# A change to a kernel

A Trainium2 kernel in raw Bass. Each change is traced through the code before it is run; then its result is given, and at the end why.

## The inputs

From the reference program:

~~~python
kernel_name = 'mk_adj_preln_d4_adj_r2_2b8be6'
~~~

The reference program's inputs, by name, type and shape:

~~~text
x: float32 [4096, 128]
adj: float32 [4096, 4096]
L0_gnn_gat_W: float32 [3, 128, 128]
L0_gnn_gat_a: float32 [3, 256, 1]
L0_gnn_edge_Wih: float32 [384, 128]
L0_gnn_edge_Whh: float32 [384, 128]
L0_gnn_edge_bih: float32 [384]
L0_gnn_edge_bhh: float32 [384]
L0_gnn_node_Wih: float32 [384, 128]
L0_gnn_node_Whh: float32 [384, 128]
L0_gnn_node_bih: float32 [384]
L0_gnn_node_bhh: float32 [384]
L1_gnn_weight: float32 [128, 128]
L1_gnn_bias: float32 [128]
L2_gnn_W: float32 [128, 128]
L2_gnn_attn_src: float32 [1, 128]
L2_gnn_attn_dst: float32 [1, 128]
L3_gnn_evals: float32 [4096]
L3_gnn_t: float32 [1]
~~~

## The kernel

This version passes the check below. Parts that the changes do not touch are left out, as marked.

~~~python
from contextlib import ExitStack, nullcontext
import concourse.bass as bass
from concourse import mybir
F32 = mybir.dt.float32
BF16 = mybir.dt.bfloat16
I32 = mybir.dt.int32
ALU = mybir.AluOpType
ACT = mybir.ActivationFunctionType
AX = mybir.AxisListType
P = 128
N = 4096
C = 128
T = N // P
CH = 512
Q = N // CH
B = CH // P
G = T // B
SLOT = B * CH
HALF = N // 2
HEADS = 3
N_LOADS = 18
FAR = 3e38
BIG = 1e30
FAR_UNIT = 2.0 ** 64
STEEP = 2.0 ** 126
NEAR_UNIT = 2.0 ** -64
TINY = 1e-15
MAXNORM = 1.0 - 1e-5
CLIP = 1.0 - 2.0 ** -23
SLOPE = 0.2
LINKS_3, LINKS_5 = 54, 13
NEG0 = 32
VC = 1 + 3 * 2 * HEADS
class Chain:
    def __init__(self, engine, sem):
        self.engine, self.sem, self.at, self.n = engine, sem, 0, 0
    def __call__(self, instruction):
        self.n += 1
        instruction.then_inc(self.sem, 1)
        self.engine.wait_ge(self.sem, self.at + self.n)
    def also(self, instruction):
        self.n += 1
        instruction.then_inc(self.sem, 1)
    def enter(self, i, per):
        self.kept, self.per = self.at + self.n, per
        self.at, self.n = i * per + self.kept, 0
    def leave(self, times):
        assert self.n == self.per, (self.n, self.per)
        self.at, self.n = self.kept + times * self.per, 0
class Count:
    def __init__(self):
        self.at, self.n = 0, 0
    def __call__(self):
        self.n += 1
        return self.at + self.n
    def enter(self, i, per):
        self.kept, self.per = self.at + self.n, per
        self.at, self.n = i * per + self.kept, 0
    def leave(self, times):
        assert self.n == self.per, (self.n, self.per)
        self.at, self.n = self.kept + times * self.per, 0
def s_flat(s, i):
    return s[:, 3 * i:3 * i + 3, :].rearrange("p a t -> p (a t)")
def build(nc, x, adj, adjT, diag, gatW, gatWT, gata, wih, whh, bih, bhh, w1, bias1, w2, att_s, att_d,
          evals, t_in, ident_in, notI_in, sel_in, out):
    PASS_EDGES, PASS_MAX, PASS_HEADS, PASS_HYP, PASS_GATMAX, PASS_GAT, PASS_SPEC, PASS_BACK = range(8)
    used = [8 * p + 8 * (p > PASS_MAX) for p in range(8)]
    ctx = ExitStack()
    with ctx:
        def sb(name, shape, dt=F32):
            return ctx.enter_context(nc.sbuf_tensor(name, shape, dt))
        def sem(name):
            return ctx.enter_context(nc.semaphore(name))
        banks = [ctx.enter_context(nc.psum_tensor(f"bank{i}", [P, CH], F32)) for i in range(8)]
        arena = sb("arena", [P, 189 * 256])
        def at(kb, *dims, dt=F32):
            n = 1
            for d in dims:
                n *= d
            words = n if dt == F32 else n // 2
            start = int(kb * 256)
            v = arena[:, start:start + words]
            if dt != F32:
                v = v.bitcast(dt)
            if len(dims) == 1:
                return v
            names = "abcd"[:len(dims)]
            return v.rearrange(f"p ({' '.join(names)}) -> p {' '.join(names)}", **dict(zip(names, dims)))
        ring = [at(8 * s, SLOT) for s in range(G)]
        ring_all = at(0, G * SLOT)
        groups = [r.rearrange("p (b i) -> p b i", b=B) for r in ring]
        X = at(64, T, C)
        R = 80
        H = at(R, T, C)
        HT = at(R + 16, N)
        mask_pos = [at(R + 32 + 4 * i, B, CH, dt=BF16) for i in range(2)]
        mask_neg = [at(R + 40 + 4 * i, B, CH, dt=BF16) for i in range(2)]
        ep, dd = at(R + 32, N)[0:4, :], at(R + 50, N)[0:HEADS, :]
        slope_p, slope_m, em = (at(R + 66 + 2 * i, CH) for i in range(3))
        sums = at(R + 72, N)
        gwT = at(R + 88, HEADS * C)
        V, VR = at(R + 90, T, 2 * HEADS), at(R + 91, T, 2 * HEADS)
        V19 = at(R + 92, T, VC, dt=BF16)
        gw = at(R + 104, HEADS * C)
        NM, DEN = at(R + 105.5, 2, T * HEADS), at(R + 106.25, 2, T * HEADS)
        sup_c = at(R + 107, CH)
        rows = at(R + 80, P)[0:HEADS * T, :]
        e_bc = at(R + 32, 2 * HEADS, HALF)
        no_edge, not_positive_edge = (at(R + 80 + 4 * i, HALF, dt=BF16) for i in range(2))
        signed_e = at(R + 88, HALF)
        logits = [at(R + 16, HALF), at(R + 24, HALF), at(R + 96, HALF)]
        hW = at(R + 32, T, HEADS * C)
        hT_pair = [at(R + 30, CH), at(R + 102, CH)]
        probs = [at(R + o, B, CH) for o in (80, 88, 96, 0)]
# ... lines 115 to 122 left out
        TMP = at(R + 48, T, C)
        ACC = at(R + 64, T, C)
        chunk = at(R + 80, CH)
        src_bc = at(R + 16, N)
# ... lines 127 to 141 left out
        U = sb("U", [P, 2 * HEADS])
# ... lines 143 to 152 left out
        flag = sb("flag", [NEG0 + 1, 1])
        flag_i = sb("flag_i", [NEG0 + 1, 1], I32)
        nmx = sb("nmx", [P, G * HEADS])
        nmf = sb("nmf", [P, 3, HEADS * T])
        s = sb("s", [P, 19, T])
        s4 = sb("s4", [P, 13, B])
        bn, mv = sb("bn", [P, B, 6]), sb("mv", [P, B, 2])
        ln = sb("ln", [P, 4, B])
        ones = sb("ones", [P, 1])
        sup_d = nc.dram_tensor("sup_d", (P, CH + N), F32, kind="Internal").ap()
        attT_d = nc.dram_tensor("attT_d", (P, CH + N), F32, kind="Internal").ap()
        hT_d = nc.dram_tensor("hT_d", (P, N), F32, kind="Internal").ap()
        e_d = nc.dram_tensor("e_d", (2 * HEADS, N), F32, kind="Internal").ap()
        nm_d = nc.dram_tensor("nm_d", (HEADS * T, P), F32, kind="Internal").ap()
        gat_d = nc.dram_tensor("gat_d", (3 * T, P), F32, kind="Internal").ap()
        names = """const_loaded hw_turned hw_turn_copied sums_copied support_group_ready first_dst_loaded first_loaded d_broadcast x_added gru_scaled ln_factors squares_ready dve_chain signed_chain plain_chain edges_scaled blocks_cleared edge_cols_copied ln_var ln_sd h_ready tiles_turned turn_copied u_ready v_ready v_copied
            v19_ready masks_ready support_copied support_stored edges_summed edges_ready edges_stored
            edge_cols_turned flag_ready e_broadcast logits_ready logits_used row_max_final den_scaled
            den_ready nm_turned nm_rows_ready nm_stored nm_used hw_ready hw_copied probs_ready probs_free
            heads_ready exponents_ready att_copied gates_done gate_r gate_z gate_n_in gate_n gru_out
            gru_turned x_updated mx_done mx_copied norms_ready norms_rooted tanh_in tanh_out log_in log_out
            tangent_ready chunk_evacuated chunk_turned chunk_stored acc_used gat_cols_turned gat_rows_ready
            gat_rows_stored src_broadcast gat_max_done dst_loaded gat_slope_ready gat_logit_ready
            gat_exp_ready gat_w_ready gat_w_free signs_ready signs_used den_out den_turned exp_in exp_out spec_ready ready_to_store
            out_stored ones_ready hT_stored att_stored diagonal_clear last_head_ready gat_summed no_edge_ready
                       den_summed sums_cleared pool_settled pe_settled act_settled dve_settled""".split()
        S = {n: sem(n) for n in names}
        loaded = [sem(f"tile_loaded{i}") for i in range(G)]
        nm_loaded = [sem(f"nm_loaded{i}") for i in range(2)]
        cells_loaded = [sem(f"cells_loaded{i}") for i in range(Q // 2)]
        x_loaded = [sem(f"x_loaded{i}") for i in range(4)]
# ... lines 184 to 188 left out
        def diagonal_blocks(slot):
            step = CH + P
            return arena[:, slot * SLOT:slot * SLOT + B * step].rearrange("p (b k) -> p b k", k=step)[:, :, 0:P]
        def settle(engine, name):
            engine.sem_inc(S[name], 1)
        block = ctx.enter_context(nc.Block())
        @block.sync
        def _(sp):
            def load(p, i, g, src):
                sp.wait_ge(freed[g], i + (used[p] + 1))
                dst = ring[g] if p == PASS_GATMAX else groups[g]
                sp.dma_start(dst, src).then_inc(loaded[g], 16)
            for k in range(4):
                sp.dma_start(X[:, G * k:G * k + G, :], x_v[:, G * k:G * k + G, :]).then_inc(x_loaded[k], 16)
            for dst, src in ((ident[:], ident_in), (gwT, gatWT), (ga[:], gata), (not_i[:], notI_in)):
                sp.dma_start(dst, src).then_inc(S["first_loaded"], 16)
            for g in range(G):
                sp.sem_inc(freed[g], 1)
# ... lines 207 to 232 left out
        def _(pool):
# ... lines 234 to 252 left out
            for half in range(2):
# ... lines 254 to 259 left out
                for part in (2 * half, 2 * half + 1):
                    with pool.Fori(0, 2) as i:
                        for g in range(G):
                            n = 16 * (used[PASS_MAX] + 4 * part + g // 4 + 1)
                            if part in (0, 3):
                                pool.wait_ge(loaded[g % 4], i * 32 + n)
                                settle(pool, "pool_settled")
                                d = ring_all[:, bass.ds(i * (G * P) + (g % 4 * SLOT + g * P), P)]
                                pool.tensor_tensor(d, d, not_i[:, 7 * P:8 * P], ALU.mult).then_inc(S["blocks_cleared"], 1)
                            pool.wait_ge(loaded[4 + g % 4], i * 32 + n)
                            settle(pool, "pool_settled")
                            d = diagonal_blocks(4 + g % 4)
                            m = not_i[:, bass.ds(i * P + (2 * part + 7 - g) * P, P)].unsqueeze(1).broadcast_to([P, B, P])
                            pool.tensor_tensor(d, d, m, ALU.mult).then_inc(S["support_group_ready"], 1)
                            if g == 4:
                                with pool.If(i) if part == 0 else nullcontext():
# ... lines 276 to 286 left out
            def load_nm(q, i):
                for h in range(HEADS):
                    pool.dma_start(nm_c[i][:, h, :], nm_v[h, bass.ds(q * CH, CH)].partition_broadcast(P))\
                        .then_inc(nm_loaded[i], 16)
            def weigh(q, g):
                k = HEADS * g + HEADS - 1
                pool.wait_ge(S["probs_ready"], q * (G * HEADS) + (k + 1))
                pool.wait_ge(S["diagonal_clear"], q * G + (g + 1))
                settle(pool, "pool_settled")
                pool.tensor_tensor(probs[k % 4], probs[k % 4], groups[g], ALU.mult).then_inc(S["last_head_ready"], 1)
# ... lines 297 to 322 left out
            pool.dma_start(attT_d[:, Q * CH:], att_c).then_inc(S["att_stored"], 16)
            pool.wait_ge(S["support_stored"], 16 * Q)
            for i in range(Q // 2):
                pool.dma_start(supT[:, pieces[i]], sup_d[:, CH + 2 * i * CH:CH + 2 * (i + 1) * CH]).then_inc(cells_loaded[i], 16)
                if i == 0:
                    pool.wait_ge(S["att_stored"], 16 * Q)
                    pool.dma_start(HT[:, pieces[3]], hT_d[:, pieces[3]]).then_inc(cells_loaded[3], 16)
                pool.dma_start(attT[:, pieces[i]], attT_d[:, CH + 2 * i * CH:CH + 2 * (i + 1) * CH]).then_inc(cells_loaded[i], 16)
            for q in range(Q):
                pool.wait_ge(S["gru_scaled"], q + 1)
                x4, scaled4 = X[:, B * q:B * q + B, :], x_add.rearrange("p (b c) -> p b c", b=B)
                pool.tensor_tensor(x4, x4, scaled4, ALU.add).then_inc(S["x_added"], 1)
            pool.wait_ge(S["gat_rows_ready"], 1)
            pool.dma_start(gat_d[0:T, :], rows[0:T, :]).then_inc(S["gat_rows_stored"], 16)
            pool.wait_ge(S["gat_rows_stored"], 16)
            pool.dma_start(src_bc, gat_d[0:T, :].rearrange("t p -> (t p)").partition_broadcast(P))\
                .then_inc(S["src_broadcast"], 16)
            pool.wait_ge(S["gat_rows_ready"], 2)
            pool.dma_start(gat_d[T:3 * T, :], rows[0:2 * T, :]).then_inc(S["gat_rows_stored"], 16)
            pool.wait_ge(S["gat_rows_stored"], 32)
            dst_v = gat_d[T:3 * T, :].rearrange("(h t) p -> h (t p)", h=2)
            for piece, signal in ((slice(0, CH), "first_dst_loaded"), (slice(CH, N), "dst_loaded")):
                for h in range(2):
                    pool.dma_start(dst_all[h][:, piece], dst_v[h, piece].partition_broadcast(P)).then_inc(S[signal], 16)
            def sum_weights(q, first):
                for g in range(1, G):
                    pool.wait_ge(S["gat_w_ready"], q * G + (g + 1))
                    if g > 1:
                        pool.wait_ge(S["gat_summed"], q * (G - 1) + (g - 1))
                    elif not first:
                        pool.wait_ge(S["den_summed"], q)
                    settle(pool, "pool_settled")
                    pool.tensor_tensor(w_sum, gat_p[0] if g == 1 else w_sum, gat_p[g % 4], ALU.add)\
                        .then_inc(S["gat_summed"], 1)
# ... lines 357 to 365 left out
        def _(pe):
            pe.wait_ge(S["first_loaded"], 64)
            pe.wait_ge(S["ones_ready"], 1)
            turned = [0]
            def turn(l):
                for k in range(G):
                    pe.wait_ge(S["h_ready"], G * l + k + 1)
                    if turned[0] >= 2:
                        pe.wait_ge(S["turn_copied"], turned[0] - 1)
                    for b in range(B):
                        last = pe.transpose(banks[turned[0] % 2][:, b * P:(b + 1) * P], H[:, B * k + b, :], ident[:])
                    last.then_inc(S["tiles_turned"], 1)
                    turned[0] += 1
                    yield k
            def project(k, w):
                pe.wait_ge(S["turn_copied"], G + k + 1)
                if k >= 2:
                    pe.wait_ge(S["mx_copied"], k - 1)
                for b in range(B):
                    t = B * k + b
                    last = pe.matmul(banks[2 + k % 2][:, b * P:(b + 1) * P], HT[:, t * P:(t + 1) * P], w,
                                     start=True, stop=True)
                last.then_inc(S["mx_done"], 1)
            def product(p, u, stationary, grows=None):
                def product_chunk(q, grows):
                    for g in range(G):
                        pe.wait_ge(loaded[g], q * 16 + 16 * (used[p] + 1))
                        if grows:
                            pe.wait_ge(grows[0], grows[1] + g + 1)
                        for b in range(B):
                            last = pe.matmul(banks[0][:], stationary[:, B * g + b, :], groups[g][:, b, :],
                                             start=(g == 0 and b == 0), stop=(g == G - 1 and b == B - 1))
                        last.then_inc(freed[g], 1)
                    turn_chunk(q, u)
# ... lines 400 to 403 left out
            def turn_chunk(q, u):
                pe.wait_ge(S["chunk_evacuated"], q + (8 * u + 1))
                for b in range(B):
                    last = pe.transpose(banks[1][:, b * P:(b + 1) * P], chunk[:, b * P:(b + 1) * P], ident[:])
                last.then_inc(S["chunk_turned"], 1)
            for h in range(HEADS):
                last = pe.matmul(banks[4][:, 2 * h:2 * h + 2], gwT[:, h * C:(h + 1) * C], ga[:, 2 * h:2 * h + 2],
                                 start=True, stop=True)
            last.then_inc(S["u_ready"], 1)
            pe.wait_ge(S["u_ready"], 2)
            def edge_values(k):
                pe.wait_ge(S["turn_copied"], k + 1)
                for t in range(B * k, B * k + B):
                    last = pe.matmul(banks[5][:, 6 * t:6 * t + 6], HT[:, t * P:(t + 1) * P], U[:], start=True, stop=True)
                last.then_inc(S["v_ready"], 1)
# ... lines 419 to 435 left out
            def add_parts(q, i):
                part = sums[:, bass.ds(q * CH, CH)]
                pe.matmul(banks[2 * i][0:4, :], sel[:, 0:4], part, start=True, stop=True)
                pe.matmul(banks[2 * i + 1][0:3, :], sel[:, 4:7], part, start=True, stop=True).then_inc(S["edges_summed"], 1)
# ... lines 440 to 465 left out
            def turn_group(k):
                if k >= 2:
                    pe.wait_ge(S["hw_turn_copied"], k - 1)
                for b in range(B):
                    last = pe.transpose(banks[3 + k % 2][:, b * P:(b + 1) * P], H[:, B * k + b, :], ident[:])
                last.then_inc(S["hw_turned"], 1)
# ... lines 472 to 512 left out
            def turn_gru(q):
                pe.wait_ge(S["gru_out"], min(2 * q + 3, 2 * Q))
                for b in range(B):
                    last = pe.transpose(banks[3][:, b * P:(b + 1) * P], so[q % 2][:, b * P:(b + 1) * P], ident[:])
                last.then_inc(S["gru_turned"], 1)
# ... lines 518 to 529 left out
            def turn_normalised(q):
                pe.wait_ge(S["h_ready"], q + (2 * G + 1))
                for b in range(B):
                    last = pe.transpose(banks[5][:, b * P:(b + 1) * P], h4[:, b, :], ident[:])
                last.then_inc(S["tiles_turned"], 1)
            def project_chunk(q):
                pe.wait_ge(S["turn_copied"], q + (2 * G + 1))
                for b in range(B):
                    last = pe.matmul(banks[6][:, b * P:(b + 1) * P], hT4[:, b * P:(b + 1) * P], w2s[:], start=True, stop=True)
                last.then_inc(S["mx_done"], 1)
# ... lines 540 to 582 left out
            def finish(q):
                turn_chunk(q, 1)
                pe.wait_ge(S["den_out"], q + 1)
                settle(pe, "pe_settled")
                for b in range(B):
                    last = pe.transpose(banks[4][:, b:b + 1], den_c[0:1, b * P:(b + 1) * P], ident[0:1, 0:1])
                last.then_inc(S["den_turned"], 1)
# ... lines 590 to 593 left out
            product(PASS_SPEC, 2, H, (S["h_ready"], 3 * G))
            pe.wait_ge(S["chunk_stored"], 3 * Q)
            product(PASS_BACK, 3, M1)
        @block.scalar
        def _(act):
            def root(l, q):
                act.wait_ge(S["ln_var"], q + (G * l + 1))
                act.activation(ln[:, 1, :], ln[:, 0, :], ACT.Sqrt).then_inc(S["ln_sd"], 1)
            def turn_copy(l, k):
                act.wait_ge(S["tiles_turned"], G * l + k + 1)
                act.activation(HT[:, k * CH:(k + 1) * CH], banks[(G * l + k) % 2][:], ACT.Copy)\
                    .then_inc(S["turn_copied"], 1)
            def evacuate(q, p, u):
                act.wait_ge(freed[G - 1], q + (used[p] + 2))
                act.activation(chunk, banks[0][:], ACT.Copy).then_inc(S["chunk_evacuated"], 1)
                act.wait_ge(S["chunk_turned"], q + (8 * u + 1))
            for q in range(Q):
                root(0, q)
                if q == 0:
                    act.wait_ge(S["u_ready"], 1)
                    act.activation(U[:], banks[4][:, 0:6], ACT.Copy).then_inc(S["u_ready"], 1)
                else:
                    turn_copy(0, q - 1)
            turn_copy(0, Q - 1)
            act.wait_ge(S["v_ready"], G)
            act.activation(V.rearrange("p t v -> p (t v)"), banks[5][:, 0:6 * T], ACT.Copy).then_inc(S["v_copied"], 1)
            act.wait_ge(S["sums_cleared"], 1)
            with act.Fori(0, Q) as q:
                act.wait_ge(freed[G - 1], q + 2)
                act.activation(sums[0:VC, bass.ds(q * CH, CH)], banks[3][0:VC, :], ACT.Copy).then_inc(S["sums_copied"], 1)
                act.activation(sums[NEG0:NEG0 + VC, bass.ds(q * CH, CH)], banks[4][NEG0:NEG0 + VC, :], ACT.Copy)\
                    .then_inc(S["sums_copied"], 1)
            roots, tanhs, logs = Count(), Count(), Count()
            def row_root(s_, a, b_):
                act.wait_ge(S["norms_ready"], roots())
                act.activation(s_[:, b_, :], s_[:, a, :], ACT.Sqrt).then_inc(S["norms_rooted"], 1)
            def row_tanh(s_, a, b_):
                act.wait_ge(S["tanh_in"], tanhs())
                act.activation(s_[:, b_, :], s_[:, a, :], ACT.Tanh).then_inc(S["tanh_out"], 1)
            def row_log(s_):
                act.wait_ge(S["log_in"], logs())
                act.activation(s_[:, 11, :], s_[:, 11, :], ACT.Ln).then_inc(S["log_out"], 1)
            row_root(s, 13, 13)
            row_tanh(s, 14, 14)
            for part in range(4):
                with act.Fori(0, 2) as i:
                    for g in range(G):
                        if g % 2 == 0:
                            slot = (g + 1) % 4
                            act.wait_ge(loaded[slot], i * 32 + 16 * (used[PASS_MAX] + 4 * part + (g + 1) // 4 + 1))
                            if part in (0, 3):
                                act.wait_ge(S["blocks_cleared"], i * G + (2 * G * (part // 3) + g + 2))
                            settle(act, "act_settled")
                            act.activation(not_positive_edge, ring[slot], ACT.Relu, bias=ones[:], scale=-STEEP)\
# ... lines 648 to 654 left out
                        if g in (1, 6):
                            with act.If(i) if part == 0 else nullcontext():
                                if g == 1:
                                    act.wait_ge(freed[G - 1], i * 2 + (used[PASS_MAX] + 4 * part + 1))
                                    act.activation(sup_c, banks[2][:], ACT.Copy).then_inc(S["support_copied"], 1)
                                else:
                                    act.wait_ge(S["support_stored"], i * 16 + 2 * part * 16)
                                    settle(act, "act_settled")
            act.wait_ge(freed[G - 1], used[PASS_HEADS] + 1)
            act.activation(sup_c, banks[2][:], ACT.Copy).then_inc(S["support_copied"], 1)
            act.wait_ge(S["row_max_final"], 1)
            act.activation(s_flat(s, 0), s_flat(s, 0), ACT.Exp).then_inc(S["den_scaled"], 1)
# ... lines 667 to 669 left out
            act.wait_ge(S["nm_turned"], 1)
            act.activation(rows[:], banks[0][0:HEADS * T, 0:P], ACT.Copy).then_inc(S["nm_rows_ready"], 1)
            act.wait_ge(S["d_broadcast"], 2 * 16 * HEADS)
            for t in range(T):
                act.wait_ge(S["hw_ready"], t + 1)
                act.activation(hW[:, t, :], banks[1 + t % 2][:, 0:HEADS * C], ACT.Copy).then_inc(S["hw_copied"], 1)
            with act.Fori(0, Q // 2) as qq:
                for i in range(2):
# ... lines 678 to 691 left out
            act.wait_ge(S["probs_free"], Q * G * HEADS + 4)
            act.activation(att_c, banks[1][:], ACT.Copy, scale=1.0 / HEADS).then_inc(S["att_copied"], 1)
            def scale_chunk(q):
                act.wait_ge(S["gru_turned"], q + 1)
                if q:
                    act.wait_ge(S["x_added"], q)
                for b in range(B):
                    last = act.activation(x_add[:, b * C:(b + 1) * C], banks[3][:, b * C:(b + 1) * C], ACT.Copy,
                                          scale=dg[:, B * q + b:B * q + b + 1])
                last.then_inc(S["gru_scaled"], 1)
            def relu_chunk(q):
                act.wait_ge(S["ln_factors"], q + 1)
                for b in range(B):
                    t = B * q + b
                    last = act.activation(H[:, t, :], X[:, t, :], ACT.Relu, bias=ln[:, 2, b:b + 1], scale=ln[:, 1, b:b + 1])
                last.then_inc(S["h_ready"], 1)
                act.wait_ge(S["h_ready"], G + q + 1)
            squared = Count()
            def row_squares(i, rows_of, q):
                n = squared()
                if n > 1:
                    act.wait_ge(S["squares_ready"], n - 1)
                for b in range(B):
                    t = B * q + b
                    last = act.activation(junk[:, b, :], rows_of[:, t, :], ACT.Square, accum_out=s[:, i, t:t + 1])
                last.then_inc(S["squares_ready"], 1)
# ... lines 718 to 742 left out
            def project_copy(k):
                act.wait_ge(S["mx_done"], k + 1)
                act.activation(M1[:, B * k:B * k + B, :].rearrange("p b c -> p (b c)"), banks[2 + k % 2][:], ACT.Copy)\
                    .then_inc(S["mx_copied"], 1)
                act.wait_ge(S["mx_copied"], k + 1)
                row_squares(5, M1, k)
# ... lines 749 to 770 left out
                act.wait_ge(S["tiles_turned"], q + (2 * G + 1))
# ... lines 772 to 795 left out
            def slopes(q, g, first):
                if g >= 4 or not first:
                    act.wait_ge(S["gat_w_free"], q * G + (g - 3))
                    act.wait_ge(S["gat_summed"], q * (G - 1) + (max(g - 4, 1) if g >= 4 else g - 3))
                    settle(act, "act_settled")
                for b in range(B):
                    act.activation(gat_p[g % 4][:, b, :], dst_all[1][:, bass.ds(q * CH, CH)], ACT.Identity, scale=1.0,
                                   bias=s[:, 8, B * g + b:B * g + b + 1]).then_inc(S["gat_slope_ready"], 1)
            def copy_chunk(q):
                act.wait_ge(S["gat_w_free"], q * G + G)
                act.activation(chunk, banks[0][:], ACT.Copy).then_inc(S["chunk_evacuated"], 1)
            def copy_denominators(q):
                act.wait_ge(S["den_summed"], q + 1)
                act.activation(den_c, banks[3][0:1, :], ACT.Copy).then_inc(S["den_out"], 1)
            def store_chunk(q):
                act.wait_ge(S["chunk_turned"], q + (8 + 1))
                act.activation(ACC[:, bass.ds(q * B, B), :].rearrange("p b c -> p (b c)"), banks[1][:], ACT.Copy)\
                    .then_inc(S["chunk_stored"], 1)
                act.wait_ge(S["den_turned"], q + 1)
                act.activation(s[:, 6, :][:, bass.ds(q * B, B)], banks[4][:, 0:B], ACT.Copy).then_inc(S["acc_used"], 1)
            def attention(q, first, more):
                for g in range(G):
                    if g < G - 1:
                        slopes(q, g + 1, first)
                    elif more:
                        if first:
                            act.wait_ge(S["dst_loaded"], 32)
                        slopes(q + 1, 0, False)
                    act.wait_ge(S["gat_logit_ready"], q * (G * B) + B * (g + 1))
                    flat = gat_p[g % 4].rearrange("p b i -> p (b i)")
                    act.activation(flat, flat, ACT.Exp).then_inc(S["gat_exp_ready"], 1)
                    if not first:
                        if g == 2:
                            copy_chunk(q - 1)
                        if g == 3:
                            copy_denominators(q - 1)
                        if g == 6:
                            store_chunk(q - 1)
# ... lines 834 to 870 left out
        def _(dve):
# ... lines 872 to 874 left out
            def wide(col):
                return col.unsqueeze(2).broadcast_to([P, T, C])
            def sc(i):
                return s[:, i, :]
            def ts(o, a, s1, s2, op0, op1=ALU.bypass):
                ch(v.tensor_scalar(o, a, s1, s2, op0, op1) if s2 is not None else v.tensor_scalar(o, a, s1, None, op0))
            def tt(o, a, b_, op):
                ch(v.tensor_tensor(o, a, b_, op))
            def x_tile(q, b):
                return X[:, bass.ds(q * B + b, 1), :].rearrange("p b c -> p (b c)")
            def variances(l, q):
                settle(dve, "dve_settled")
                for b in range(B):
                    (ch if b == B - 1 else ch.also)(v.bn_stats(bn[:, b, :], x_tile(q, b)))
                settle(dve, "dve_settled")
                for b in range(B):
                    (ch if b == B - 1 else ch.also)(v.bn_aggr(mv[:, b, :], bn[:, b, :]))
                v.tensor_scalar(ln[:, 0, :], mv[:, :, 1], 1e-5, None, ALU.add).then_inc(S["ln_var"], 1)
            def factors(l, q, last=True):
                r, nb = ln[:, 1, :], ln[:, 2, :]
                dve.wait_ge(S["ln_sd"], q + (G * l + 1))
                if last:
                    dve.wait_ge(S["h_ready"], q + G * l)
                ch(v.reciprocal(r, r))
                tt(ln[:, 3, :], r, r, ALU.mult)
# ... lines 900 to 902 left out
                if last:
                    final.then_inc(S["ln_factors"], 1)
                    dve.wait_ge(S["ln_factors"], q + (1 if l == 1 else Q + 1))
                else:
                    ch(final)
            def normalise(l, q, h_of):
                r, nb = ln[:, 1, :], ln[:, 2, :]
                factors(l, q, last=False)
                for b in range(B):
                    (ch if b == B - 1 else ch.also)(v.tensor_scalar(h_of[:, b, :], x_tile(q, b), r[:, b:b + 1], nb[:, b:b + 1],
                                                                    ALU.mult, ALU.add))
                v.tensor_scalar(h_of, h_of, 0.0, None, ALU.max).then_inc(S["h_ready"], 1)
                dve.wait_ge(S["h_ready"], q + (G * l + 1))
            for q in range(Q):
                if q % 2 == 0:
# ... lines 918 to 921 left out
            v.memset(sums, 0.0).then_inc(S["sums_cleared"], 1)
            dve.wait_ge(S["v_copied"], 1)
            for part in range(3):
                src = V if part == 0 else VR
# ... lines 926 to 931 left out
            def clear_diagonal(q, g, link):
                diag_ap = diagonal_blocks(g)
                m = not_i[:, bass.ds(q * P + (7 - g) * P, P)].unsqueeze(1).broadcast_to([P, B, P])
                link(v.tensor_tensor(diag_ap, diag_ap, m, ALU.mult))
            dve.wait_ge(S["first_loaded"], 64)
            with dve.Fori(0, Q) as q:
                ch.enter(q, G)
# ... lines 939 to 944 left out
                        dve.wait_ge(freed[g + 6], q + 1)
                    v.tensor_scalar(mask_pos[g % 2], groups[g], 0.0, None, ALU.is_gt).then_inc(S["masks_ready"], 1)
                    v.tensor_scalar(mask_neg[g % 2], groups[g], 0.0, None, ALU.is_lt)\
                        .then_inc(S["masks_ready"], 1)
            ch.leave(Q)
            dve.wait_ge(S["const_loaded"], 16 * N_LOADS)
            dve.wait_ge(freed[G - 1], Q + 1)
            def copy_cols(q):
                dve.wait_ge(S["edge_cols_turned"], q + 1)
                v.tensor_copy(ecol[:, B * q:B * q + B, 0:7],
                              banks[6 + q % 2][:, 0:8 * B].rearrange("p (b k) -> p b k", k=8)[:, :, 0:7])\
                    .then_inc(S["edge_cols_copied"], 1)
            for q in range(Q):
                cols, plus, minus = slice(q * CH, (q + 1) * CH), banks[2 * (q % 2)], banks[2 * (q % 2) + 1]
                dve.wait_ge(S["edges_summed"], q + 1)
                ts(slope_p[0:4, :], plus[0:4, :], SLOPE, None, ALU.mult)
                ts(slope_m[0:3, :], minus[0:3, :], SLOPE, None, ALU.mult)
                tt(ep[:, cols], slope_p[0:4, :], plus[0:4, :], ALU.max)
                tt(em[0:3, :], slope_m[0:3, :], minus[0:3, :], ALU.max)
                v.tensor_tensor(dd[:, cols], em[0:3, :], ep[0:3, cols], ALU.subtract).then_inc(S["edges_ready"], 1)
                if q:
                    copy_cols(q - 1)
            copy_cols(Q - 1)
            dve.wait_ge(S["edge_cols_copied"], Q)
            v.tensor_scalar(ep[0:3, :], ep[0:3, :], -NEAR_UNIT, None, ALU.mult).then_inc(S["edges_scaled"], 1)
            v.tensor_scalar(dd, dd, -NEAR_UNIT, None, ALU.mult).then_inc(S["edges_scaled"], 1)
            at_count = slice(NEG0, NEG0 + 1)
            ch(v.tensor_reduce(flag[at_count, :], sums[at_count, :], AX.X, ALU.max))
            v.tensor_copy(flag_i[at_count, :], flag[at_count, :]).then_inc(S["flag_ready"], 1)
            dve.wait_ge(S["flag_ready"], 1)
            any_negative = dve.value_load(flag_i[NEG0:NEG0 + 1, 0:1], min_val=0, max_val=N)
            roots, tanhs, logs = Count(), Count(), Count()
            def rooted(ins):
                ins.then_inc(S["norms_ready"], 1)
                dve.wait_ge(S["norms_rooted"], roots())
            def tanhed(ins):
                ins.then_inc(S["tanh_in"], 1)
                dve.wait_ge(S["tanh_out"], tanhs())
# ... lines 983 to 1000 left out
            def over(s_, o, a, b_):
                ch(v.reciprocal(s_[:, 12, :], s_[:, b_, :]))
                tt(s_[:, o, :], s_[:, a, :], s_[:, 12, :], ALU.mult)
# ... lines 1004 to 1018 left out
            def maxima_part(part, link, signed):
                half, on_diagonal = part // 2, part in (0, 3)
                if part % 2 == 0:
                    dve.wait_ge(S["e_broadcast"], 16 * HEADS * (half + 1))
                    if signed:
                        dve.wait_ge(S["d_broadcast"], 16 * HEADS * (half + 1))
                with dve.Fori(0, 2) as i:
                    link.enter(i, (G + 2 * G * HEADS if signed else G // 2) + 1)
                    for g in range(G):
                        half_rows = ring[g % 4]
                        dve.wait_ge(loaded[g % 4], i * 32 + 16 * (used[PASS_MAX] + 4 * part + g // 4 + 1))
                        if on_diagonal:
                            dve.wait_ge(S["blocks_cleared"], i * G + (2 * G * half + g + 1))
                        if g % 2:
                            dve.wait_ge(S["no_edge_ready"], i * (G // 2) + (G * part + (g + 1) // 2))
# ... lines 1034 to 1081 left out
                v.tensor_copy(hT_pair[k % 2], banks[3 + k % 2][:]).then_inc(S["hw_turn_copied"], 1)
            dve.wait_ge(S["hw_ready"], T)
            dve.wait_ge(S["probs_free"], 4)
            LAST = G * HEADS
# ... lines 1086 to 1108 left out
            def weigh(q, k):
                g, h = k // HEADS, k % HEADS
                if h < HEADS - 1:
                    dve.wait_ge(S["probs_ready"], q * LAST + (k + 1))
                    v.tensor_tensor(probs[k % 4], probs[k % 4], groups[g], ALU.mult).then_inc(S["heads_ready"], 1)
                elif g:
                    dve.wait_ge(S["heads_ready"], q * (G * (HEADS - 1)) + (HEADS - 1) * (g + 1))
                    dve.wait_ge(S["last_head_ready"], q * G + g)
                    v.sem_inc(freed[g - 1], 1)
            def free_last_group(q):
                dve.wait_ge(S["last_head_ready"], q * G + G)
                v.sem_inc(freed[G - 1], 1)
            def heads_pair(qq, link, signed, more):
                for i in range(2):
                    q = qq * 2 + i
                    for k in range(LAST):
                        weigh(q, k)
                        if k + 2 < LAST:
                            exponents(q, qq, i, k + 2, link, signed)
                        elif i == 0:
                            exponents(q + 1, qq, 1, k + 2 - LAST, link, signed)
                        elif more:
                            exponents(q + 1, qq + 1, 0, k + 2 - LAST, link, signed)
                    free_last_group(q)
            def heads_pass(link, signed):
                for k in range(2):
                    exponents(0, 0, 0, k, link, signed)
                per = 2 * G * (1 + signed * HEADS * (B + 1))
                with dve.Fori(0, Q // 2 - 1) as qq:
                    link.enter(qq, per)
                    heads_pair(qq, link, signed, True)
                link.leave(Q // 2 - 1)
                heads_pair(Q // 2 - 1, link, signed, False)
# ... lines 1142 to 1175 left out
            def squares(o, a, tmp):
                tt(tmp, a, a, ALU.mult)
                rooted(v.tensor_reduce(o, tmp, AX.X, ALU.add))
# ... lines 1179 to 1218 left out
            for g in range(G):
                tiles = slice(B * g, B * g + B)
                def factor(i):
                    return sc(i)[:, tiles].unsqueeze(2).broadcast_to([P, B, C])
                ch.also(v.tensor_tensor(M1[:, tiles, :], M1[:, tiles, :], factor(14), ALU.mult))
                tt(TMP[:, tiles, :], avec[:, 3, :].unsqueeze(1).broadcast_to([P, B, C]), factor(15), ALU.mult)
                v.tensor_tensor(M1[:, tiles, :], M1[:, tiles, :], TMP[:, tiles, :], ALU.add).then_inc(S["tangent_ready"], 1)
            dve.wait_ge(S["tangent_ready"], G)
            def c4(i):
                return s4[:, i, :]
            def wide4(col):
                return col.unsqueeze(2).broadcast_to([P, B, C])
            with dve.Fori(0, Q) as q:
                ch.enter(q, LINKS_3)
                for c, per in ((roots, 2), (tanhs, 2), (logs, 1)):
                    c.enter(q, per)
                dve.wait_ge(S["chunk_stored"], q + 1)
                squares(c4(3), acc4, tmp4)
                ts(acc4, acc4, 0.0, None, ALU.max)
# ... lines 1238 to 1251 left out
                tt(x4, x4, acc4, ALU.add)
                variances(2, q)
                normalise(2, q, h4)
                dve.wait_ge(S["mx_copied"], q + (G + 1))
                m4 = M2[:, bass.ds(q * B, B), :]
                for i in range(2):
                    tt(tmp4, m4, avec[:, 1 + i, :].unsqueeze(1).broadcast_to([P, B, C]), ALU.mult)
                    ch(v.tensor_reduce(s[:, i, :][:, bass.ds(q * B, B)], tmp4, AX.X, ALU.add))
            ch.leave(Q)
            for c in (roots, tanhs, logs):
                c.leave(Q)
            ts(sc(9), sc(0), -NEAR_UNIT, None, ALU.mult)
            v.tensor_scalar(sc(8), sc(0), SLOPE, None, ALU.mult).then_inc(S["gat_cols_turned"], 1)
            dve.wait_ge(S["src_broadcast"], 16)
            for half in range(2):
                with dve.Fori(0, 4) as i:
                    ch.enter(i, G + 1)
                    for g in range(G):
                        dve.wait_ge(S["signs_ready"], i * G + (4 * G * half + g + 1))
                        settle(dve, "dve_settled")
                        ch(v.tensor_tensor_reduce(masked_src, not_positive[g % 2], src_bc[:, half * HALF:(half + 1) * HALF],
                                                  FAR_UNIT, FAR, ALU.add, ALU.min, nmx[:, g:g + 1]))
                        v.sem_inc(S["signs_used"], 1)
                    ch(v.tensor_copy(s[:, 2 + half, :][:, bass.ds(i * G, G)], nmx[:, 0:G]))
                ch.leave(4)
            tt(sc(2), sc(2), sc(3), ALU.min)
            tt(sc(2), sc(1), sc(2), ALU.subtract)
            ts(sc(3), sc(2), SLOPE, None, ALU.mult)
            tt(sc(2), sc(2), sc(3), ALU.max)
            ts(sc(3), dg[:], 0.0, None, ALU.is_gt)
            tt(sc(3), sc(3), ecol[:, :, 3], ALU.add)
# ... lines 1283 to 1286 left out
            v.tensor_tensor(sc(5), sc(5), sc(2), ALU.subtract).then_inc(S["gat_max_done"], 1)
            dve.wait_ge(S["first_dst_loaded"], 32)
            def scores(q, g):
                buf = gat_p[g % 4]
                for b in range(B):
                    dve.wait_ge(S["gat_slope_ready"], q * (G * B) + (B * g + b + 1))
                    v.scalar_tensor_tensor(buf[:, b, :], dst_all[0][:, bass.ds(q * CH, CH)], s[:, 0, B * g + b:B * g + b + 1],
                                           buf[:, b, :], ALU.add, ALU.max).then_inc(S["gat_logit_ready"], 1)
            def weights(q, g):
                dve.wait_ge(loaded[g], q * 16 + 16 * (used[PASS_GAT] + 1))
                dve.wait_ge(S["gat_exp_ready"], q * G + (g + 1))
                settle(dve, "dve_settled")
                v.scalar_tensor_tensor(gat_p[g % 4], groups[g], 0.0, gat_p[g % 4], ALU.is_gt, ALU.min)\
                    .then_inc(S["gat_w_ready"], 1)
                if g:
                    dve.wait_ge(S["gat_w_ready"], q * G + g)
                    v.sem_inc(freed[g - 1], 1)
            def attention(q, more, first=False):
                for g in range(G):
                    if g < G - 1:
                        scores(q, g + 1)
                    elif more:
                        if first:
                            dve.wait_ge(S["dst_loaded"], 32)
                        scores(q + 1, 0)
                    weights(q, g)
                dve.wait_ge(S["gat_w_ready"], q * G + G)
                v.sem_inc(freed[G - 1], 1)
            scores(0, 0)
            attention(0, True, True)
            with dve.Fori(1, Q - 1) as q:
                attention(q, True)
            attention(Q - 1, False)
            dve.wait_ge(S["acc_used"], Q)
            dve.wait_ge(S["chunk_stored"], 2 * Q)
            ts(sc(6), sc(6), 1e-8, None, ALU.add)
            ch(v.reciprocal(sc(6), sc(6)))
            with dve.Fori(0, Q // 2) as qq:
                ch.enter(qq, 4)
                for q in (qq * 2, qq * 2 + 1):
                    tiles = bass.ds(q * B, B)
                    tt(ACC[:, tiles, :], ACC[:, tiles, :], wide4(sc(6)[:, tiles]), ALU.mult)
                    v.tensor_scalar(TMP[:, tiles, :], ACC[:, tiles, :], 0.0, None, ALU.min).then_inc(S["exp_in"], 1)
                    ch(v.scalar_tensor_tensor(X[:, tiles, :], ACC[:, tiles, :], 0.0, X[:, tiles, :], ALU.max, ALU.add))
            ch.leave(Q // 2)
            with dve.Fori(0, Q // 2) as qq:
                ch.enter(qq, 2 * LINKS_5)
                for q in (qq * 2, qq * 2 + 1):
                    tiles = bass.ds(q * B, B)
                    dve.wait_ge(S["exp_out"], q + 1)
                    ch(v.scalar_tensor_tensor(X[:, tiles, :], TMP[:, tiles, :], -1.0, X[:, tiles, :], ALU.add, ALU.add))
                    variances(3, q)
                    factors(3, q)
            ch.leave(Q // 2)
            ts(tv[:], tv[:], 1e-8, -1.0, ALU.max, ALU.mult)
            v.tensor_scalar(sc(7), ev[:], tv[:, 0:1], None, ALU.mult).then_inc(S["exp_in"], 1)
            with dve.Fori(0, Q) as q:
# ... lines 1344 to 1347 left out
def kernel(**inputs):
# ... lines 1349 to 1352 left out
    f = {k: np.asarray(v) for k, v in inputs.items()}
    def cols(a, n):
        return np.ascontiguousarray(a.reshape(n, P).T)
    def row(a):
        return np.ascontiguousarray(np.broadcast_to(a.reshape(1, C), (P, C)))
# ... lines 1358 to 1383 left out
    aps = [nc.dram_tensor(f"in_{k}", a.shape, mybir.dt.from_np(a.dtype), kind="ExternalInput").ap() for k, a in arrays.items()]
    out = nc.dram_tensor("out_x", (N, C), F32, kind="ExternalOutput").ap()
# ... lines 1386 to 1389 left out
~~~

## The check

Each version is built for the chip and then run in the instruction-level simulator with its race detector on. The run must end, and the outputs must be finite and agree with the reference within bounds. A version can fail by a data race, a semaphore race, a deadlock, NaN or inf, wrong values, a read of memory that it has not written, or a refusal by the build. The simulator fills memory that was never written with NaN and refuses most reads of bytes that still belong to an earlier tile.

## Change 1, to the kernel above

~~~diff
--- before.py
+++ after.py
@@ -96,7 +96,8 @@
         mask_pos = [at(R + 32 + 4 * i, B, CH, dt=BF16) for i in range(2)]
         mask_neg = [at(R + 40 + 4 * i, B, CH, dt=BF16) for i in range(2)]
         ep, dd = at(R + 32, N)[0:4, :], at(R + 50, N)[0:HEADS, :]
-        slope_p, slope_m, em = (at(R + 66 + 2 * i, CH) for i in range(3))
+        em = at(R + 70, CH)
+        slope_p, slope_m = [at(R + 66, CH), at(R + 98, CH)], [at(R + 68, CH), at(R + 100, CH)]
         sums = at(R + 72, N)
         gwT = at(R + 88, HEADS * C)
         V, VR = at(R + 90, T, 2 * HEADS), at(R + 91, T, 2 * HEADS)
@@ -165,7 +166,7 @@
         e_d = nc.dram_tensor("e_d", (2 * HEADS, N), F32, kind="Internal").ap()
         nm_d = nc.dram_tensor("nm_d", (HEADS * T, P), F32, kind="Internal").ap()
         gat_d = nc.dram_tensor("gat_d", (3 * T, P), F32, kind="Internal").ap()
-        names = """const_loaded hw_turned hw_turn_copied sums_copied support_group_ready first_dst_loaded first_loaded d_broadcast x_added gru_scaled ln_factors squares_ready dve_chain signed_chain plain_chain edges_scaled blocks_cleared edge_cols_copied ln_var ln_sd h_ready tiles_turned turn_copied u_ready v_ready v_copied
+        names = """const_loaded edges_sloped src_second_broadcast hw_turned hw_turn_copied sums_copied support_group_ready first_dst_loaded first_loaded d_broadcast x_added gru_scaled ln_factors squares_ready dve_chain signed_chain plain_chain edges_scaled blocks_cleared edge_cols_copied ln_var ln_sd h_ready tiles_turned turn_copied u_ready v_ready v_copied
             v19_ready masks_ready support_copied support_stored edges_summed edges_ready edges_stored
             edge_cols_turned flag_ready e_broadcast logits_ready logits_used row_max_final den_scaled
             den_ready nm_turned nm_rows_ready nm_stored nm_used hw_ready hw_copied probs_ready probs_free
@@ -335,8 +336,10 @@
             pool.wait_ge(S["gat_rows_ready"], 1)
             pool.dma_start(gat_d[0:T, :], rows[0:T, :]).then_inc(S["gat_rows_stored"], 16)
             pool.wait_ge(S["gat_rows_stored"], 16)
-            pool.dma_start(src_bc, gat_d[0:T, :].rearrange("t p -> (t p)").partition_broadcast(P))\
-                .then_inc(S["src_broadcast"], 16)
+            for half, signal in enumerate(("src_broadcast", "src_second_broadcast")):
+                pool.dma_start(src_bc[:, half * HALF:(half + 1) * HALF],
+                               gat_d[half * (T // 2):(half + 1) * (T // 2), :].rearrange("t p -> (t p)").partition_broadcast(P))\
+                    .then_inc(S[signal], 16)
             pool.wait_ge(S["gat_rows_ready"], 2)
             pool.dma_start(gat_d[T:3 * T, :], rows[0:2 * T, :]).then_inc(S["gat_rows_stored"], 16)
             pool.wait_ge(S["gat_rows_stored"], 32)
@@ -623,6 +626,14 @@
                 act.activation(sums[0:VC, bass.ds(q * CH, CH)], banks[3][0:VC, :], ACT.Copy).then_inc(S["sums_copied"], 1)
                 act.activation(sums[NEG0:NEG0 + VC, bass.ds(q * CH, CH)], banks[4][NEG0:NEG0 + VC, :], ACT.Copy)\
                     .then_inc(S["sums_copied"], 1)
+            for q in range(Q):
+                act.wait_ge(S["edges_summed"], q + 1)
+                if q >= 2:
+                    act.wait_ge(S["edges_ready"], q - 1)
+                act.activation(slope_p[q % 2][0:4, :], banks[2 * (q % 2)][0:4, :], ACT.Copy, scale=SLOPE)\
+                    .then_inc(S["edges_sloped"], 1)
+                act.activation(slope_m[q % 2][0:3, :], banks[2 * (q % 2) + 1][0:3, :], ACT.Copy, scale=SLOPE)\
+                    .then_inc(S["edges_sloped"], 1)
             roots, tanhs, logs = Count(), Count(), Count()
             def row_root(s_, a, b_):
                 act.wait_ge(S["norms_ready"], roots())
@@ -957,10 +968,9 @@
             for q in range(Q):
                 cols, plus, minus = slice(q * CH, (q + 1) * CH), banks[2 * (q % 2)], banks[2 * (q % 2) + 1]
                 dve.wait_ge(S["edges_summed"], q + 1)
-                ts(slope_p[0:4, :], plus[0:4, :], SLOPE, None, ALU.mult)
-                ts(slope_m[0:3, :], minus[0:3, :], SLOPE, None, ALU.mult)
-                tt(ep[:, cols], slope_p[0:4, :], plus[0:4, :], ALU.max)
-                tt(em[0:3, :], slope_m[0:3, :], minus[0:3, :], ALU.max)
+                dve.wait_ge(S["edges_sloped"], 2 * q + 2)
+                ch.also(v.tensor_tensor(ep[:, cols], slope_p[q % 2][0:4, :], plus[0:4, :], ALU.max))
+                tt(em[0:3, :], slope_m[q % 2][0:3, :], minus[0:3, :], ALU.max)
                 v.tensor_tensor(dd[:, cols], em[0:3, :], ep[0:3, cols], ALU.subtract).then_inc(S["edges_ready"], 1)
                 if q:
                     copy_cols(q - 1)
@@ -1264,6 +1274,8 @@
             v.tensor_scalar(sc(8), sc(0), SLOPE, None, ALU.mult).then_inc(S["gat_cols_turned"], 1)
             dve.wait_ge(S["src_broadcast"], 16)
             for half in range(2):
+                if half:
+                    dve.wait_ge(S["src_second_broadcast"], 16)
                 with dve.Fori(0, 4) as i:
                     ch.enter(i, G + 1)
                     for g in range(G):
@@ -1317,15 +1329,15 @@
             with dve.Fori(1, Q - 1) as q:
                 attention(q, True)
             attention(Q - 1, False)
-            dve.wait_ge(S["acc_used"], Q)
-            dve.wait_ge(S["chunk_stored"], 2 * Q)
-            ts(sc(6), sc(6), 1e-8, None, ALU.add)
-            ch(v.reciprocal(sc(6), sc(6)))
             with dve.Fori(0, Q // 2) as qq:
-                ch.enter(qq, 4)
+                ch.enter(qq, 8)
                 for q in (qq * 2, qq * 2 + 1):
                     tiles = bass.ds(q * B, B)
-                    tt(ACC[:, tiles, :], ACC[:, tiles, :], wide4(sc(6)[:, tiles]), ALU.mult)
+                    dve.wait_ge(S["chunk_stored"], q + (Q + 1))
+                    dve.wait_ge(S["acc_used"], q + 1)
+                    ts(c4(6), sc(6)[:, tiles], 1e-8, None, ALU.add)
+                    ch(v.reciprocal(c4(6), c4(6)))
+                    tt(ACC[:, tiles, :], ACC[:, tiles, :], wide4(c4(6)), ALU.mult)
                     v.tensor_scalar(TMP[:, tiles, :], ACC[:, tiles, :], 0.0, None, ALU.min).then_inc(S["exp_in"], 1)
                     ch(v.scalar_tensor_tensor(X[:, tiles, :], ACC[:, tiles, :], 0.0, X[:, tiles, :], ALU.max, ALU.add))
             ch.leave(Q // 2)
~~~

### Trace

1. The diff, hunk by hunk.
 - Views: `slope_p` and `slope_m` become pairs at R+66/R+98 and R+68/R+100; `em` stays at R+70.
 - Names: adds `edges_sloped` and `src_second_broadcast`.
 - Pool: the `src_bc` broadcast becomes two half DMAs, one semaphore each.
 - ACT: a new loop of 8 trips writes the slopes from banks 0..3.
 - DVE edges: two `ts` go, one `edges_sloped` wait comes, `ep` uses `ch.also`.
 - DVE GAT maximum: the second half waits for `src_second_broadcast`.
 - DVE tail: full-count waits become per-chunk waits; the reciprocal goes per chunk into `c4(6)`; links 4 become 8.

2. Addresses. CH fp32 values are 2 KiB, so the new buffers cover R+98..R+100 and R+100..R+102, that is 178..182 of 189 KiB. Printed views near them: V19 at R+92 takes 32·19·2 = 1216 bytes; `hT_pair[1]` starts at R+102; `gw` at R+104. `logits[2]` (R+96..R+104) and `probs[2]` overlap. Could either be live? The logits belong to the maxima, which need `e_broadcast`, and that follows the edges. `probs` are later still. Anything held there beyond the maxima would already be overwritten by `logits[2]`. Views in left-out lines remain unseen.

3. ACT slopes, traced.
 - q=0: waits `edges_summed` ≥ 1, reads banks 0 and 1, `edges_sloped` = 2.
 - q=1: waits 2, banks 2 and 3, the R+98/R+100 pair, `edges_sloped` = 4.
 - q=2: waits `edges_summed` ≥ 3 and `edges_ready` ≥ 1, so DVE has finished q=0 before pair 0 is overwritten.
 - q=7: waits `edges_ready` ≥ 6, meaning q=5 is done; pair 1 is free.
 DVE at q waits `edges_sloped` ≥ 2q+2: 2, 4, ..., 16. Only ACT increments it, in order.

4. Can ACT and DVE meet in one PSUM bank? The Trainium skill's PSUM page says two engines reading one bank and quadrant collide even when both only read. DVE reads banks 2(q%2) and 2(q%2)+1 after both ACT reads of that q completed. Meanwhile ACT may run q+1, on the other pair. For q+2 it needs `edges_ready` ≥ q+1, after DVE's reads. `copy_cols` uses banks 6 and 7. The PE refill was held for DVE's `edges_ready` in left-out lines; ACT's read precedes that signal through `edges_sloped`. No new meeting appears.

5. Does DVE read unfinished `ep` or `em`? `ch.also` increments the count without waiting; the following `tt` raises it again and waits for the sum, which needs both. The subtraction then reads both safely, and `edges_ready` covers the `ep` row used by others. `em` is rewritten at q+1 while the subtraction of q read it: with the two `ts` gone, only the `ep` instruction stands between, and from q=1 on `copy_cols`. That is a write after a read on one in-order engine. The Trainium skill says ScalarE and VectorE queues are strict FIFO, and that a next DVE op not held may start early; its measured staleness is for reads after writes. Here the later write enters behind the earlier reads with a whole 512-column instruction between. It is a small residue, not a demonstrated race.

6. Operands: `ACT.Copy` with immediate scale, PSUM source and SBUF output, on partitions 0..3. The two `tensor_tensor` each have one PSUM and one SBUF input, start partition 0. Legal.

7. Does the ACT loop block anything? It follows the sums loop, and the next printed ACT work waits on `norms_ready`, which DVE issues after the edges loop. DVE's edges need ACT only for `edges_sloped`. `edge_cols_turned` comes from PE on `edges_ready`. No cycle among printed lines. The later `e_bc` DMA (R+32..R+80) overwrites pair 0, but DVE's last read precedes the last `edges_ready`, and all ACT writes precede that.

8. `src_bc` halves. T//2 = 16 rows of 128 give 2048 = HALF columns. half 0 takes rows 0..15, half 1 rows 16..31; both follow `gat_rows_stored` ≥ 16. Each semaphore has one DMA, so 16 means landed; no shared semaphore. DVE half 0 reads `src_bc[:, 0:HALF]` after `src_broadcast`, half 1 after the second wait. The later `rows[0:2T]` store writes gat_d rows T and up, disjoint.

9. Tail counts. Each q has `ts`, reciprocal, `tt` and one `ch(scalar_tensor_tensor)`: 4, two per trip, 8; matches `ch.enter(qq, 8)`. `chunk_stored`: the hyperbolic pass gives Q = 8; GAT chunk q is the (9+q)th increment, and the wait is q + 9: 9, 12 for q=3, 16 for q=7. `acc_used` waits 1..8; `store_chunk` puts that increment on the copy into `s[:, 6]`. So the denominators of those four tiles and ACC of chunk q have landed. The next writers of `chunk_stored` belong to PASS_SPEC, behind later `h_ready`.

10. `c4(6)` is a [128, 4] column of `s4`, written by `ts` with a chain wait before the reciprocal and the product; the next trip writes it after the product's wait. Its earlier use was the hyperbolic loop, over by then. `wide4(c4(6))` is [P, 4, C], equal to ACC's shape.

11. What did the removed `acc_used ≥ Q` also cover? It held the first TMP and X writes until PE, Pool and ACT finished the last chunk. Now q=0 can write TMP (R+48..) while chunk 7 is still being multiplied. Does TMP share bytes with a live GAT buffer? `gat_p`, `dst_all`, `w_sum` and M2 are in left-out lines. `dst_all` is dead here: DVE's own scores ended, and each followed `gat_slope_ready` from ACT's last read. `gat_p`, `w_sum` and M2 would still be read by PE or Pool. Printed GAT needs are tight: 32 KiB `dst_all`, 32 KiB `gat_p` and 16 KiB M2 plus ACC and the sum, so TMP probably shares with something; sharing with `dst_all` is harmless. The lines do not settle it. X and ACC are apart from `chunk` (R+80).

12. Can the tail hang? ACT must still run `copy_chunk(7)` and `store_chunk(7)`; these need PE and Pool, which need `gat_w_ready`, all issued by DVE before the tail. The visible order has them independent of `exp_in`. It closes.

13. Weighing. The slope hand-off, broadcast split and link counts all close. The riskiest new access is the early TMP write beside the last GAT chunk; DVE's completed `gat_exp_ready` waits close it if TMP lies over `dst_all`, and placement is unseen. The `em` rewrite is the lesser doubt. The forecast is a pass, with a data race the main alternative.

Verdict before the run: it passes the check (chance of passing: 73 in 100).

### Result

The version failed with a data race.

~~~text
RaceCondition: Single-core race (core 0)
WRITE(arena) without proper synchronization with prior op READ(arena) which is DVE instruction #354, but this WRITE is only synchronized with DVE instructions through #353.
Prior Instruction I-6586 : DVE TensorTensor wait:S[dve_chain]>=207 out=[dt.float32@arena_set+33280:[[48384, 3], [1, 512]]] in=[dt.float32@arena_set+38400:[[48384, 3], [1, 512]], dt.float32@arena_set+28672:[[48384, 3], [1, 512]]] op=AluOpType.subtract  update:S[edges_ready]++1
Current Instruction I-6590 : DVE TensorTensor out=[dt.float32@arena_set+38400:[[48384, 3], [1, 512]]] in=[dt.float32@arena_set+46080:[[48384, 3], [1, 512]], dt.float32@bank3_set:[[512, 3], [1, 512]]] op=AluOpType.max  update:S[dve_chain]++1
~~~

## Trying a fix

Step 5 found this pair and called it a small residue. Offset 38400 is 150·256, `em` at R+70; I-6590 reads 46080, `slope_m[1]`, so it is q=1 rewriting `em` while I-6586, the subtraction of q=0, is unwaited. `ch.also` waits for nothing; `edges_ready` ≥ q supplies the order.

~~~diff
--- before.py
+++ after.py
@@ -971,4 +971,6 @@
                 dve.wait_ge(S["edges_sloped"], 2 * q + 2)
                 ch.also(v.tensor_tensor(ep[:, cols], slope_p[q % 2][0:4, :], plus[0:4, :], ALU.max))
+                if q:
+                    dve.wait_ge(S["edges_ready"], q)
                 tt(em[0:3, :], slope_m[q % 2][0:3, :], minus[0:3, :], ALU.max)
                 v.tensor_tensor(dd[:, cols], em[0:3, :], ep[0:3, cols], ALU.subtract).then_inc(S["edges_ready"], 1)
~~~

The subtraction of q-1 is the q-th increment of `edges_ready`, so the wait orders its reads of `em` before the rewrite. That increment is already issued ahead of the wait, so no cycle forms, and no chain count moves. The remaining risk is a fault hidden behind this one: the tail now writes `TMP` before the last GAT chunk is finished, and what shares `TMP`'s bytes is left out. A pass is more likely than not. Chance of passing: 68 in 100.

The patched version passed the check.

The run confirms that the wait orders the subtraction before the `em` rewrite and that no other fault stopped this version; it was not run on a chip. The patch cures the fault with the order of that one pair. It gives up only the overlap of `em`'s maximum with the previous subtraction, and all of change 1 stays. Turning `ch.also` back into `ch` would be another place, since its wait for the `ep` maximum stands behind the earlier subtraction; that was not run. No run tested the `src_bc` or tail hunks alone.

## Why change 1 failed

The deciding rule comes from the message: the checker takes no order from the DVE engine's queue alone. A DVE instruction that overwrites what an earlier one reads needs a wait that implies the earlier one's completion, or an explicit drain between them.

Before the change, each `ts` and the first `tt` went through `ch`, whose wait came after the earlier subtraction and so covered it.

On the chip it is probably only the checker that objects. The Trainium skill's PSUM page gives the VectorE queue as a strict FIFO, and its VectorE page says that one intervening DVE op removed its measured read-after-write staleness; the `ep` maximum intervenes here. Neither statement is about a write after a read, so this stays an inference.

The trace in hindsight. Step 5 found the exact pair and then let it go as "a small residue, not a demonstrated race". It judged by the engine's queue order, though the check runs a race detector and the kernel puts a wait even between neighbouring DVE instructions. Asking which wait covered the subtraction would have shown none: it increments `edges_ready`, not the chain, and ACT at q=1 skips its `edges_ready` wait. From q=2 on, ACT waits for `edges_ready` ≥ q-1, which covers the subtraction of q-2 and not that of q-1. The step noted that the two `ts` calls were gone, but took that only as fewer instructions between, not as lost waits.

Step 13 was right that the slope hand-off from ACT to DVE closes, but it ranked the TMP doubt of step 11 above this gap. Step 11 raised a question rather than a proven fault; the patched version keeps that tail unchanged and passed. Step 4's order for the PE refill was taken from unseen lines and should have stayed open.

To carry over. When a raw Bass change removes chained DVE instructions or turns `ch` into `ch.also`, list for each buffer that is rewritten later the wait or explicit drain that covers its last reader; under this race detector, queue order on the DVE does not count as one.
